# A change to a kernel

A Trainium2 kernel in raw Bass for eight cores. Each change is traced through the code before it is run; then its result is given, and at the end why.

## The inputs

From the reference program:

~~~python
kernel_name = 'mk_sandwich_d1_jaxref_1024_4cd6b0'
def setup_inputs(seed: int = 0):
    np.random.seed(seed)
    _w = jnp.asarray
    def _L0_attn_setup():
        import jax, jax.numpy as jnp
        import numpy as np
        B, N, QD = (4, 4096, 1024)
        HEADS, DIM_HEAD = (8, 64)
        HID = HEADS * DIM_HEAD
        SCALE = DIM_HEAD ** (-0.5)
        key = jax.random.key(seed)
        ks = jax.random.split(key, 6)
        s_in = 1.0 / np.sqrt(QD)
        s_h = 1.0 / np.sqrt(HID)
        return {'x': jax.random.normal(ks[0], (B, N, QD), dtype=jnp.float32), 'Wq': jax.random.uniform(ks[1], (QD, HID), jnp.float32, -s_in, s_in), 'Wk': jax.random.uniform(ks[2], (QD, HID), jnp.float32, -s_in, s_in), 'Wv': jax.random.uniform(ks[3], (QD, HID), jnp.float32, -s_in, s_in), 'Wo': jax.random.uniform(ks[4], (HID, QD), jnp.float32, -s_h, s_h), 'bo': jax.random.uniform(ks[5], (QD,), jnp.float32, -s_h, s_h)}
    _L0_attn_in = _L0_attn_setup()
    def _L0_ffn_setup():
        import jax, jax.numpy as jnp
        import numpy as np
        TOP_K = 2
        key = jax.random.key(seed)
        ks = jax.random.split(key, 8)
        B, S, D = (2, 2048, 1024)
        N_r, N_s = (16, 2)
        u = jax.random.normal(ks[0], (B, S, D), dtype=jnp.float32)
        centroids = jax.random.normal(ks[1], (N_r, D), dtype=jnp.float32)
        expert_biases = jnp.zeros((N_r,), dtype=jnp.float32)
        Wr = jax.random.normal(ks[2], (N_r, D, D), dtype=jnp.float32) * (1.0 / np.sqrt(D))
        br = jax.random.normal(ks[3], (N_r, D), dtype=jnp.float32) * 0.01
        Ws = jax.random.normal(ks[4], (N_s, D, D), dtype=jnp.float32) * (1.0 / np.sqrt(D))
        bs = jax.random.normal(ks[5], (N_s, D), dtype=jnp.float32) * 0.01
        return {'u': u, 'centroids': centroids, 'expert_biases': expert_biases, 'Wr': Wr, 'br': br, 'Ws': Ws, 'bs': bs}
    _L0_ffn_in = _L0_ffn_setup()
    _d = {
        "L0_attn_x": _L0_attn_in["x"],
        "L0_attn_Wq": _L0_attn_in["Wq"],
        "L0_attn_Wk": _L0_attn_in["Wk"],
        "L0_attn_Wv": _L0_attn_in["Wv"],
        "L0_attn_Wo": _L0_attn_in["Wo"],
        "L0_attn_bo": _L0_attn_in["bo"],
        "L0_ffn_centroids": _L0_ffn_in["centroids"],
        "L0_ffn_expert_biases": _L0_ffn_in["expert_biases"],
        "L0_ffn_Wr": _L0_ffn_in["Wr"],
        "L0_ffn_br": _L0_ffn_in["br"],
        "L0_ffn_Ws": _L0_ffn_in["Ws"],
        "L0_ffn_bs": _L0_ffn_in["bs"],
    }
    _x0 = _d["L0_attn_x"]
    _d["L0_attn_x"] = jax.random.normal(jax.random.fold_in(jax.random.key(seed), 1), (8, 4096, 1024), dtype=_x0.dtype)
    del _x0
    return _d
~~~

## The kernel

This version passes the check below. Parts that the changes do not touch are left out, as marked.

~~~python
from contextlib import contextmanager
import numpy as np
import ml_dtypes
import concourse.bass as bass
import concourse.mybir as mybir
from concourse.bass_utils import run_bass_kernel_spmd
F32 = mybir.dt.float32
BF16 = mybir.dt.bfloat16
U32 = mybir.dt.uint32
I32 = mybir.dt.int32
AF = mybir.ActivationFunctionType
ALU = mybir.AluOpType
AX = mybir.AxisListType
N_CORES = 8
NTOK = 4096
D = 1024
P = 128
NT = NTOK // P
NG = NT // 4
HEADS = 8
DH = 64
HID = 512
SCALE = DH ** -0.5
NE = 16
NSH = 2
EPS = 1e-5
# ... lines 27 to 33 stand in the diff
        self.lists = {k: [] for k in "PVAGS"}
        self.count = {}
        self.token = {}
# ... lines 37 to 39 left out
    def put(self, eng, key, fn, chan=None, n=1):
        chan, step = (chan, 16 * n) if chan else (eng, 1)
        self.count[chan] = self.count.get(chan, 0) + step
        assert key not in self.token, key
        self.token[key] = (chan, self.count[chan])
        self.lists[eng].append((fn, chan, step))
    def wait(self, e, *key):
        chan, value = self.token[key]
        mark = (self.now, chan)
        if self.seen.get(mark, 0) < value:
            self.seen[mark] = value
            e.wait_ge(self.sem[chan], value)
# ... lines 52 to 64 left out
    for reg, (c, _) in zip(regs, cols):
# ... lines 66 to 75 left out
def build_nc():
# ... lines 77 to 84 left out
    bo = ext("bo", [P, D])
    cen = ext("cen", [P, 8 * NE])
    ebi = ext("ebi", [P, NE])
    wr = ext("wr", [NE, P, WSZ])
    ws = ext("ws", [NSH, P, WSZ])
    brr = ext("brr", [NE, D])
    bss = ext("bss", [NSH, D])
# ... lines 92 to 98 left out
    wbf = internal("wbf", [NE + 1, P, WSZ], BF16)
    ud = internal("ud", [NTOK, D], BF16)
    lst = internal("lst", [NBLK * P, 2], BF16)
    yr = internal("yr", [2 * NTOK, D], F32)
    gtd = internal("gtd", [NE + NSH, NTOK], BF16)
    size = 212736
    base, _ = nc.bump_sbuf(size, "left", align_bytes=128)
    AT = nc.alloc_sbuf_tensor_at
    def at(name, shape, dt, off):
        return AT(name, shape, dt, offset=base + off)
    XH = 0
    WB = 131072
    V8 = WB + 3 * 16384
    CN = V8 + 8192
    xh = [at(f"xh{t}", [P, D], F32, XH + t * 4096) for t in range(NT)]
    cur = [CN]
    def const(name, shape, dt):
        n = int(np.prod(shape[1:])) * (2 if dt == BF16 else 4)
        t = at(name, shape, dt, cur[0])
        cur[0] += (n + 31) // 32 * 32
        return t
    sq = const("sq", [P, 4 * P], BF16)
    eye = sq[:, 0:P]
    upper = sq[:, P:2 * P]
    ones = sq[:, 2 * P:3 * P]
    rows3 = sq[:, 3 * P:4 * P]
    ct = const("ct", [P, 8 * NE], BF16)
    ebr = const("ebr", [P, NE], F32)
    cst = const("cst", [P, 80], F32)
    iota16 = cst[:, 0:16]
    ebase = cst[:, 16:32]
# ... lines 130 to 136 left out
    gate = const("gate", [P, 2 * NT], F32)
    cA = const("cA", [P, NT], F32)
    nm2 = const("nm2", [P, NT], F32)
    rs2 = const("rs2", [P, NT], F32)
# ... lines 141 to 152 left out
    ssb = const("ssb", [P, 4], F32)
# ... lines 154 to 159 stand in the diff
    mx = const("mx", [P, 32], F32)
# ... lines 161 to 165 left out
    Mc = const("Mc", [P, 80], BF16)
    M4 = const("M4", [P, 64], BF16)
# ... lines 168 to 173 left out
    TM = (cur[0] + 127) // 128 * 128
    assert TM + 17408 <= size, TM
    OV = RES * 4096
# ... lines 177 to 186 left out
    Mb = at("Mb", [P, 4 * D], BF16, V8)
    qs = [at(f"qs{i}", [P, HID], F32, TM + i * 2048) for i in range(2)]
    qe = [at(f"qe{i}", [P, HID], F32, TM + 4096 + i * 2048) for i in range(2)]
    qn = [at(f"qn{i}", [P, HID], BF16, TM + 8192 + i * 1024) for i in range(2)]
    Esb = at("Esb", [P, 512], F32, TM + 10240)
# ... lines 192 to 198 stand in the diff
    uT = [at(f"uT{i}", [P, D], BF16, TM + i * 2048) for i in range(2)]
    wsa = at("wsa", [P, D], F32, TM + 4096)
    wsb = at("wsb", [P, D], F32, TM + 8192)
    wsc = at("wsc", [P, D], BF16, TM + 12288)
    gts = at("gts", [NE, 512], BF16, TM + 16384)
# ... lines 204 to 219 stand in the diff
    pa = [PA(f"pa{i}", [P, 1024], F32) for i in range(2)]
    pm = [pa[0][:, 0:512], pa[0][:, 512:1024], pa[1][:, 0:512], pa[1][:, 512:1024]]
    pT = [PA(f"pT{i}", [P, 1024], BF16) for i in range(2)]
# ... lines 223 to 228 stand in the diff
    class Ring:
# ... lines 230 to 236 left out
        def bank(self, key):
            return self.users[key][0]
# ... lines 239 to 242 left out
    rT = Ring(2)
# ... lines 244 to 253 stand in the diff
            e.memset(Mc[:], 0.0)
# ... lines 255 to 262 left out
    def X(t):
        def f(e):
            if t >= RES + 4:
                wait(e, "H", t - 4)
            if t >= 8:
                wait(e, "X", t - 8)
            return [e.dma_start(out=xt(t)[:], in_=xin[t * P:(t + 1) * P, :])]
        put("S", ("X", t), f, f"d_x{t % 8}")
# ... lines 271 to 296 left out
        def f(e):
            wait(e, "RS", g)
            if t >= 2:
                wait(e, "TH", t - 2)
            return e.tensor_scalar(hb[t % 2][:], xt(t)[:], ag[g % 2][:, 2 * i:2 * i + 1],
                                   rs[g % 2][:, i:i + 1], ALU.subtract, ALU.mult)
        put("V", ("H", t), f)
    def TH(t):
        key = ("TH", t)
# ... lines 306 to 318 left out
        def f(e):
            wait(e, "TH", t)
            if g >= 2:
                wait(e, "Q", 4 * (g - 2) + 3)
            o = hT[g % 2][:].rearrange("p (k n) -> p k n", k=8)[:, :, i * P:(i + 1) * P]
            return e.copy(o, pT[rT.bank(("TH", t))][:].rearrange("p (k n) -> p k n", k=8))
        put("A", ("EH", t), f)
    def K(g, c):
        key = ("K", g, c)
# ... lines 328 to 372 left out
        def f(e):
            wait(e, "TK", g, 3)
            if g >= 1:
                wait(e, "E", g - 1)
            return e.copy(ek[h][:], pK[h])
# ... lines 378 to 380 left out
        key = ("V", t)
# ... lines 382 to 393 left out
        def f(e):
            wait(e, "V", t)
            if t >= 4:
                wait(e, "E", t // 4 - 1)
            return e.copy(vb[t % 4][:], pm[rM.bank(("V", t))])
        put("A", ("EV", t), f)
    def E(g):
        key = ("E", g)
# ... lines 402 to 416 left out
        def f(e):
            wait(e, "DK", g)
            wait(e, "EU", g - 1)
            return e.activation(alk[:], dmk[:], AF.Exp)
# ... lines 421 to 439 left out
        key = ("Q", t)
# ... lines 441 to 465 left out
        def f(e):
            wait(e, "QS", t)
            if t >= 2:
                wait(e, "QN", t - 2)
            return e.activation(qe[t % 2][:], qs[t % 2][:], AF.Exp)
        put("A", ("QE", t), f)
    def QR(t):
        def f(e):
            wait(e, "QE", t)
            if t >= 2:
                wait(e, "QN", t - 2)
            e.tensor_reduce(qsm[t % 2][:].rearrange("p (h o) -> p h o", o=1), heads(qe[t % 2][:]), AX.X, ALU.add)
            e.drain()
            return e.reciprocal(rq[t % 2][:], qsm[t % 2][:])
        put("V", ("QR", t), f)
    def QN(t):
        def f(e):
            wait(e, "QR", t)
            if t >= 2:
                wait(e, "TQ", t - 2)
            return e.tensor_tensor(heads(qn[t % 2][:]), heads(qe[t % 2][:]), over(rq[t % 2][:]), ALU.mult)
        put("G", ("QN", t), f)
    def TQ(t):
        key = ("TQ", t)
        rT.take(key, ("EQ", t))
        def f(e):
            wait(e, "QN", t)
            rT.free(e, key)
            for c in range(4):
                m = e.transpose(pT[rT.bank(key)][:, c * P:(c + 1) * P], qn[t % 2][:, c * P:(c + 1) * P], eye)
            return m
        put("P", key, f)
    def EQ(t):
        def f(e):
# ... lines 500 to 515 stand in the diff
        for t in range(4):
# ... lines 517 to 535 stand in the diff
                QR(p[3])
# ... lines 537 to 539 left out
            KM(g, 0)
# ... lines 541 to 546 stand in the diff
            if n:
                ST(n[1])
            KM(g, 1)
# ... lines 550 to 561 stand in the diff
                ST(n[3])
# ... lines 563 to 567 left out
            if g:
# ... lines 569 to 596 stand in the diff
                TH(n[3])
# ... lines 598 to 619 stand in the diff
            EQ(t[1])
# ... lines 621 to 624 left out
        QR(t)
# ... lines 626 to 641 stand in the diff
            e.drain()
            for c in range(4):
                for h in range(2):
                    r = slice(h * DH, (h + 1) * DH)
                    k = slice(c * P + h * DH, c * P + (h + 1) * DH)
# ... lines 647 to 652 stand in the diff
            wait(e, "CX")
            rT.free(e, key)
            for c in range(4):
                m = e.transpose(pT[rT.bank(key)][:, c * P:(c + 1) * P], ctx[:, c * P:(c + 1) * P], eye)
# ... lines 657 to 662 stand in the diff
                rM.take(mk, ("ME", c, o))
# ... lines 664 to 669 left out
                put("P", mk, mm)
# ... lines 671 to 679 stand in the diff
            e.drain()
            e.tensor_tensor(bof[:], bof[:], bo3[:], ALU.subtract)
            e.drain()
            e.tensor_copy(bo3[32:64, :], bof[32:64, :])
            e.tensor_copy(bo3[64:96, :], bof[64:96, :])
            e.drain()
            e.tensor_tensor(bof[64:96, :], bof[64:96, :], bo3[64:96, :], ALU.subtract)
            e.drain()
            return e.tensor_copy(bo3[64:96, :], bof[64:96, :])
# ... lines 689 to 704 stand in the diff
                wait(e, "Y", t - 2)
# ... lines 706 to 713 left out
    def S1(t):
        def f(e):
            wait(e, "W", t)
            if t >= 2:
                wait(e, "R1", t - 2)
# ... lines 719 to 724 left out
    def R1(t):
        def f(e):
            wait(e, "S1", t)
            if t >= 2:
                wait(e, "Y", t - 2)
            e.activation(lv[t % 2][:, 0:1], ag[t % 2][:, 1:2], AF.Ln, bias=epsc[:])
            e.drain()
            return e.activation(rs[t % 2][:, 0:1], lv[t % 2][:, 0:1], AF.Exp, scale=-0.5)
        put("A", ("R1", t), f)
    def Y(t):
        def f(e):
# ... lines 736 to 739 left out
            e.scalar_tensor_tensor(xh[t][:], pa[t % 2][:], rs[t % 2][:, 0:1], xh[t][:], ALU.mult, ALU.add,
                                   accum_out=sml[t % 2][:, 0:1])
# ... lines 742 to 744 left out
    def SQ(t):
# ... lines 746 to 756 left out
    def U(t):
        def f(e):
            wait(e, "SQ", t)
            return e.tensor_scalar(ub[t % 8][:], xh[t][:], nm2[:, t:t + 1], rs2[:, t:t + 1], ALU.add, ALU.mult)
        put("V", ("U", t), f)
    def TU(t):
        key = ("TU", t)
        rT.take(key, ("EU2", t))
        def f(e):
            wait(e, "U", t)
            rT.free(e, key)
            for k in range(8):
                m = e.transpose(pT[rT.bank(key)][:, k * P:(k + 1) * P], ub[t % 8][:, k * P:(k + 1) * P], eye)
            return m
        put("P", key, f)
    def EU2(t):
        def f(e):
            wait(e, "TU", t)
            if t >= 2:
                wait(e, "SC", t - 2)
            return e.copy(uT[t % 2][:], pT[rT.bank(("TU", t))][:])
        put("A", ("EU2", t), f)
    def SC(t):
        b, i = divmod(t, 4)
        def f(e):
            wait(e, "EU2", t)
            if t == 0:
# ... lines 784 to 790 stand in the diff
            return m
        put("P", ("SC", t), f)
    def g4(ap):
        return ap.rearrange("p (i c) -> p i c", i=4)
    def bc(ap):
        return ap.rearrange("p (i o) -> p i o", o=1).to_broadcast([P, 4, 16])
    def bt(ap):
        return ap.rearrange("p (o c) -> p o c", o=1).to_broadcast([P, 4, 16])
    def RA(b):
        def f(e):
            wait(e, "SC", 4 * b + 3)
            if b == 0:
                wait(e, "ebr")
# ... lines 804 to 819 left out
        def f(e):
            wait(e, "RA", b)
            if b >= 1:
                wait(e, "RB", b - 1)
            return e.activation(e4[:], d4[:], AF.Exp)
        put("A", ("RX", b), f)
    def RB(b):
        def f(e):
# ... lines 828 to 842 left out
            e.drain()
# ... lines 844 to 847 left out
            e.drain()
            for i in range(4):
                m = e.tensor_tensor(Mc[:, 16 * (i + 1):16 * (i + 2)], Mc[:, 16 * i:16 * (i + 1)],
                                    M4[:, 16 * i:16 * (i + 1)], ALU.add)
                e.drain()
            e.tensor_tensor(g4(rt1[:]), g4(oh[0][:]), bc(gate[:, 8 * b:8 * b + 4]), ALU.mult)
            e.tensor_tensor(g4(rt2[:]), g4(oh[1][:]), bc(gate[:, 8 * b + 4:8 * b + 8]), ALU.mult)
            e.drain()
            return e.tensor_tensor(Gb[:], rt1[:], rt2[:], ALU.add)
        put("V", ("RB", b), f)
# ... lines 858 to 865 stand in the diff
        rT.take(key, ("EG", b))
        def f(e):
            wait(e, "RB", b)
            rT.free(e, key)
            for i in range(4):
                m = e.transpose(pT[rT.bank(key)][0:NE, i * P:(i + 1) * P], Gb[:, i * 16:(i + 1) * 16], eye)
            return m
        put("P", key, f)
    def EG(b):
        def f(e):
            wait(e, "TG", b)
            if b >= 1:
                wait(e, "GD", b - 1)
            return e.copy(gts[:], pT[rT.bank(("TG", b))][0:NE, 0:512])
# ... lines 880 to 883 left out
        put("S", ("GD", b), g, "d_gd")
# ... lines 885 to 891 stand in the diff
            e.drain()
            e.tensor_reduce(posf[:, 0:4].rearrange("p (i o) -> p i o", o=1), g4(rt1[:]), AX.X, ALU.add)
            e.tensor_reduce(posf[:, 4:8].rearrange("p (i o) -> p i o", o=1), g4(rt2[:]), AX.X, ALU.add)
            e.drain()
            return e.tensor_copy(pos[:, 8 * b:8 * b + 8], posf[:])
        put("V", ("RC", b), f)
    def UO(t):
        def f(e):
            wait(e, "U", t)
            return [e.dma_start(out=ud[t * P:(t + 1) * P, :], in_=ub[t % 8][:])]
        put("S", ("UO", t), f, f"d_u{t % 8}")
    def SCAT(b):
        def f(e):
            wait(e, "RC", b)
# ... lines 906 to 911 left out
                bounds_check=last_row[0], oob_is_err=False) for k in range(2) for i in range(4)]
# ... lines 913 to 983 stand in the diff
        T = s4[:, 16:32]
        S = s4[:, 32:48]
        A = s4[:, 48:64]
        B = d4[:, 0:16]
        ohx = d4[:, 16:32]
# ... lines 989 to 1003 stand in the diff
            e.tensor_tensor(big.rearrange("p (a c) -> p a c", a=16),
# ... lines 1005 to 1054 left out
        key = ("TL",)
        rT.take(key, ("TX",))
        def tl(e):
            wait(e, "LI")
            rT.free(e, key)
            l2 = lt[:].rearrange("p (c d) -> p c d", d=2)
            for d in range(2):
# ... lines 1062 to 1067 stand in the diff
            dr = e.drain
# ... lines 1069 to 1076 left out
            return e.tensor_tensor(uidx[:], low[:], big[:, 0:80], ALU.add)
# ... lines 1078 to 1084 stand in the diff
                for t in range(NT - 8, NT):
                    wait(e, "UO", t)
# ... lines 1087 to 1100 stand in the diff
                return [e.dma_start(out=wfull[:, bass.ds(off, WSZ)],
                                    in_=wbf[bass.ds(exp, 1), :, :].rearrange("a p c -> (a p) c"), cond=new)]
        put("S", ("LD", j), f, f"d_ld{j % 4}")
    def XG(j):
        def f(e):
            if j == 0:
                wait(e, "TX")
# ... lines 1108 to 1120 stand in the diff
        def f(e):
# ... lines 1122 to 1128 stand in the diff
        def f(e):
            wait(e, "TX2", j)
            if j == 0:
                wait(e, "TX")
            if j >= 2:
                wait(e, "MM2", j - 2)
# ... lines 1135 to 1139 left out
    def MM2(j):
        def f(e, o):
            wait(e, "EX", j)
            if o == 0:
                if j < 3:
                    wait(e, "LD0", j)
# ... lines 1146 to 1153 left out
        def f0(e):
            f(e, 0)
            with from_table(nc, e, "PE", tabi, j, ((0, 2 * WSZ),)) as (off,):
                for o in range(2):
# ... lines 1158 to 1162 left out
                    if o == 0:
                        m.then_inc(Q.sem["P"], 1)
# ... lines 1165 to 1167 left out
        put("P", ("MM2", j), f0)
# ... lines 1169 to 1175 stand in the diff
                return e.copy(ro[j % 3][:, s], pa[j % 2][:, s])
            return e.tensor_copy(ro[j % 3][:, s], pa[j % 2][:, s])
        put("A" if o == 0 else "V", ("EO", j, o), f)
    def YS(j):
        def f(e):
            wait(e, "EO", j, 0)
            wait(e, "EO", j, 1)
            return [e.indirect_dma_start(
                out=yr[:], out_offset=bass.IndirectOffsetOnAxis(ap=yidx[:, j:j + 1], axis=0),
# ... lines 1185 to 1205 stand in the diff
            MM2(j)
            EO(j, 0)
            EO(j, 1)
# ... lines 1209 to 1214 stand in the diff
                wait(e, "YS", NSLOT - 1)
                wait(e, "YS", NSLOT - 2)
                wait(e, "YS", NSLOT - 3)
            if t >= 2:
                wait(e, "TS", t - 2)
            return e.tensor_scalar(ub2[t % 2][:], xh[t][:], nm2[:, t:t + 1], rs2[:, t:t + 1], ALU.add, ALU.mult)
        put("V", ("UR", t), f)
    def TS(t):
        key = ("TS", t)
        rT.take(key, ("ES", t))
        def f(e):
            wait(e, "UR", t)
            rT.free(e, key)
            for k in range(8):
                m = e.transpose(pT[rT.bank(key)][:, k * P:(k + 1) * P], ub2[t % 2][:, k * P:(k + 1) * P], eye)
            return m
        put("P", key, f)
# ... lines 1232 to 1247 stand in the diff
                wait(e, "BSX")
                wait(e, "EO", NSLOT - 1, 0)
                wait(e, "EO", NSLOT - 1, 1)
            if t >= 2:
                wait(e, "C1", t - 2)
            for o in range(2):
# ... lines 1254 to 1294 stand in the diff
        put("V", ("C3", t), h)
    def RF(t):
# ... lines 1297 to 1325 stand in the diff
        put("G", ("O", t), g)
        def h(e):
            wait(e, "O", t)
            return [e.dma_start(out=out[t * P:(t + 1) * P, :], in_=zo[t % 2][:])]
        put("S", ("OUT", t), h, f"d_o{t % 2}")
    def last_pass():
        def gtx_f(e):
            wait(e, "GD", NG - 1)
# ... lines 1334 to 1365 stand in the diff
            wait(e, "OUT", NT - 1)
            return e.drain()
# ... lines 1368 to 1370 left out
        def f(e):
            wait(e, "set")
            return e.memset(hv[:], 0.5)
# ... lines 1374 to 1386 left out
    for name in Q.count:
        Q.sem[name] = nc.alloc_semaphore("s_" + name)
    with nc.Block() as block:
        @block.sync
        def _(e):
            Q.emit("S", e)
        @block.gpsimd
        def _(e):
# ... lines 1395 to 1399 left out
        def _(e):
            Q.emit("P", e)
        @block.vector
        def _(e):
# ... lines 1404 to 1460 left out
~~~

## The check

Each version is built for the chip and then run in the instruction-level simulator with its race detector on. The run must end, and the outputs must be finite and agree with the reference within bounds. A version can fail by a data race, a semaphore race, a deadlock, NaN or inf, wrong values, a read of memory that it has not written, or a refusal by the build. The simulator fills memory that was never written with NaN and refuses most reads of bytes that still belong to an earlier tile.

## Change 1, to the kernel above

~~~diff
--- before.py
+++ after.py
@@ -27,7 +27,8 @@
 CAP = NTOK // P
 NBLK = (NE + 2) * CAP
 NSLOT = 2 * NTOK // P + NE - 1
-RES = 20
+RES = 16
+NCH = (NE - 3) * 8
 WSZ = 8 * D
 class Queues:
     def __init__(self):
@@ -154,6 +155,7 @@
     nqm = [const(f"nqm{i}", [P, 8], F32) for i in range(2)]
     qsm = [const(f"qsm{i}", [P, 8], F32) for i in range(2)]
     rq = [const(f"rq{i}", [P, 8], F32) for i in range(2)]
+    fb = [const(f"fb{i}", [P, 4], F32) for i in range(2)]
     sml = [const(f"sml{i}", [P, 16], F32) for i in range(2)]
     RO = cur[0]
     s4 = const("s4", [P, 64], F32)
@@ -192,7 +194,9 @@
     ctx = at("ctx", [P, 512], BF16, TM + 12288)
     ctxT = at("ctxT", [P, 512], BF16, TM + 13312)
     bo3 = at("bo3", [P, D], BF16, TM + 14336)
-    bof = at("bof", [P, D], F32, OV + 16384)
+    bof = at("bof", [P, D], F32, WB + 32768)
+    fst = [at(f"fst{i}", [P, D], F32, OV + 49152 + i * 4096) for i in range(3)]
+    bst = [at(f"bst{i}", [P, D], BF16, OV + 61440 + i * 2048) for i in range(2)]
     qT = [at(f"qT{t}", [P, HID], BF16, WB + (t * 1024 if t < 16 else 32768 + (t - 16) * 1024))
           for t in range(NT)]
     ub = [at(f"ub{i}", [P, D], BF16, WB + 16384 + i * 2048) for i in range(8)]
@@ -204,16 +208,15 @@
     uidx = at("uidx", [P, 80], U32, TM + 16384)
     yidx = at("yidx", [P, 80], U32, TM + 16704)
     wfull = at("wfull", [P, 3 * WSZ], BF16, WB)
-    xs = [at(f"xs{i}", [P, D], BF16, V8 + i * 2048) for i in range(3)]
+    xs = [at(f"xs{i}", [P, D], BF16, V8 + i * 2048) for i in range(4)]
     xsT = [at(f"xsT{i}", [P, D], BF16, TM + i * 2048) for i in range(2)]
     ro = [at(f"ro{i}", [P, D], F32, TM + 4096 + i * 4096) for i in range(3)]
-    r1 = [at(f"r1_{i}", [P, D], F32, WB + i * 4096) for i in range(3)]
-    r2 = [at(f"r2_{i}", [P, D], F32, WB + 32768 + i * 4096) for i in range(3)]
+    rr = [at(f"rr{i}", [P, D], F32, WB + (i * 4096 if i < 4 else 32768)) for i in range(5)]
+    zo = [at(f"zo{i}", [P, D], F32, WB + 36864 + i * 4096) for i in range(2)]
+    uT2 = [at(f"uT2_{i}", [P, D], BF16, WB + 45056 + i * 2048) for i in range(2)]
     gtx = at("gtx", [NE + NSH, NTOK], BF16, V8)
-    acc = [at(f"acc{i}", [P, D], F32, TM + i * 4096) for i in range(2)]
-    ub2 = [at(f"ub2_{i}", [P, D], BF16, TM + 8192 + i * 2048) for i in range(2)]
-    uT2 = [at(f"uT2_{i}", [P, D], BF16, TM + 12288 + i * 2048) for i in range(2)]
-    zo = [at(f"zo{i}", [P, D], F32, WB + (12288 if i == 0 else 45056)) for i in range(2)]
+    acc = [at(f"acc{i}", [P, D], F32, TM + i * 4096) for i in range(3)]
+    ub2 = [at(f"ub2_{i}", [P, D], BF16, TM + 12288 + i * 2048) for i in range(2)]
     brx = at("brx", [NE + NSH, D], BF16, RO)
     assert TM + 17408 <= size, (TM, size)
     PA = nc.alloc_psum_tensor
@@ -223,6 +226,7 @@
     pkf = PA("pkf", [P, 1024], F32)
     pK = [pkf[:, i * 512:(i + 1) * 512].bitcast(BF16) for i in range(2)]
     psr = pkf[:, 0:512]
+    prk = pkf[:, 512:1024]
     last_row = []
     Q = Queues()
     put, wait = Q.put, Q.wait
@@ -244,10 +248,15 @@
     rM = Ring(4)
     def setup():
         put("S", ("sq",), lambda e: [e.dma_start(out=sq[:], in_=sq_in[:])], "d_sq")
+        for t in range(4):
+            X(t)
         put("S", ("cst",), lambda e: [e.dma_start(out=cst[:], in_=cst_in[:])], "d_cst")
         put("S", ("ent",), lambda e: [e.dma_start(out=ent[:], in_=ent_in[:])], "d_ent")
+        put("S", ("ebr",), lambda e: [e.dma_start(out=ebr[:], in_=ebi[:])], "d_ebr")
+        for t in range(4, 8):
+            X(t)
+        put("S", ("bof",), lambda e: [e.dma_start(out=bof[:], in_=bo[:])], "d_bof")
         put("S", ("lst",), lambda e: [e.dma_start(out=lst[:], in_=blank[:])], "d_lst")
-        put("S", ("ebr",), lambda e: [e.dma_start(out=ebr[:], in_=ebi[:])], "d_ebr")
         def v0(e):
             e.memset(epsc[:], EPS)
             e.memset(ones16[:], 1.0)
@@ -500,16 +509,46 @@
             wait(e, "TQ", t)
             return e.copy(qT[t][:], pT[rT.bank(("TQ", t))][:, 0:512])
         put("A", ("EQ", t), f)
-    def prep(m):
-        def f(e):
-            if m >= 2:
-                wait(e, "V" if m < 12 else "W", (m - 2) // 2 * 4 + 3 if m < 12 else 4 * (m - 12) + 2)
-            return [e.dma_start(out=wbf[m].rearrange("p (a c) -> (p a) c", a=8),
-                                in_=wr[m].rearrange("p (a c) -> (p a) c", a=8))]
-        put("G", ("prep", m), f, f"d_p{m % 4}")
+    def chunk(n):
+        return wr[3 + n // 8][:, n % 8 * D:(n % 8 + 1) * D], wbf[3 + n // 8][:, n % 8 * D:(n % 8 + 1) * D]
+    def PL(n):
+        def f(e):
+            if n >= 3:
+                wait(e, "PX", n - 3)
+            return [e.dma_start(out=fst[n % 3][:], in_=chunk(n)[0])]
+        put("S", ("PL", n), f, f"d_pl{n % 3}")
+    def PX(n):
+        def f(e):
+            wait(e, "PL", n)
+            if n >= 2:
+                wait(e, "PS", n - 2)
+            if n % 2:
+                return e.tensor_copy(bst[n % 2][:], fst[n % 3][:])
+            return e.copy(bst[n % 2][:], fst[n % 3][:])
+        put("G" if n % 2 else "A", ("PX", n), f)
+    def PS(n):
+        def f(e):
+            wait(e, "PX", n)
+            return [e.dma_start(out=chunk(n)[1], in_=bst[n % 2][:])]
+        put("S", ("PS", n), f, f"d_ps{n % 2}")
+    todo = [0]
+    def prep():
+        n = todo[0]
+        todo[0] += 1
+        if n == 0:
+            PL(0)
+            PL(1)
+        if n + 2 < NCH:
+            PL(n + 2)
+        PX(n)
+        if n:
+            PS(n - 1)
+        if n == NCH - 1:
+            PS(n)
+    def X4(g, i):
+        if 4 * g + 8 + i < NT:
+            X(4 * g + 8 + i)
     def first_pass():
-        for t in range(16):
-            X(t)
         for t in range(4):
             ST(t)
         RS(0)
@@ -517,19 +556,11 @@
             H(t)
             TH(t)
             EH(t)
-        prep(0)
-        prep(1)
+        B3()
         for g in range(NG):
             n = [4 * g + 4 + i for i in range(4)] if g + 1 < NG else []
             p = [4 * g - 4 + i for i in range(4)] if g else []
             t = [4 * g + i for i in range(4)]
-            for i in range(4):
-                if 16 + 4 * g + i < NT:
-                    X(16 + 4 * g + i)
-            if g >= 1:
-                for m in range(2 + (g - 1) * 2, 2 + g * 2):
-                    if m < 12:
-                        prep(m)
             K(g, 0)
             if p:
                 TQ(p[2])
@@ -541,6 +572,7 @@
             if p:
                 EQ(p[2])
             KE(g, 0)
+            prep()
             K(g, 1)
             if p:
                 TQ(p[3])
@@ -550,12 +582,14 @@
             if p:
                 EQ(p[3])
             KE(g, 1)
+            prep()
             K(g, 2)
             TK(g, 0)
             if n:
                 ST(n[2])
             KM(g, 2)
             KE(g, 2)
+            prep()
             K(g, 3)
             TK(g, 1)
             if n:
@@ -569,28 +603,37 @@
                 AL(g)
             if n:
                 H(n[0])
+            X4(g, 0)
             EV(t[0])
+            prep()
             V(t[1])
             TK(g, 3)
             if n:
                 H(n[1])
                 TH(n[0])
+            X4(g, 1)
             EK(g, 0)
             EK(g, 1)
             if n:
                 EH(n[0])
             EV(t[1])
+            prep()
             V(t[2])
             if n:
                 TH(n[1])
                 H(n[2])
                 EH(n[1])
+            X4(g, 2)
+            if g == NG - 1:
+                WO()
             EV(t[2])
+            prep()
             V(t[3])
             if n:
                 TH(n[2])
                 H(n[3])
                 EH(n[2])
+            X4(g, 3)
             EV(t[3])
             QQ(t[0])
             if n:
@@ -598,22 +641,29 @@
                 EH(n[3])
             QS(t[0])
             QE(t[0])
+            prep()
             QQ(t[1])
             E(g)
             QS(t[1])
             QR(t[0])
             QN(t[0])
             QE(t[1])
+            prep()
             QQ(t[2])
             TQ(t[0])
             EU(g)
+            if g == NG - 1:
+                CX()
             QS(t[2])
             QR(t[1])
             QN(t[1])
             EQ(t[0])
             QE(t[2])
+            prep()
             QQ(t[3])
             TQ(t[1])
+            if g == NG - 1:
+                TC()
             QS(t[3])
             QR(t[2])
             QN(t[2])
@@ -626,16 +676,12 @@
         QN(t)
         TQ(t)
         EQ(t)
-    def middle():
-        def bof_f(e):
-            wait(e, "E", NG - 1)
-            wait(e, "Q", NT - 1)
-            return [e.dma_start(out=bof[:], in_=bo[:])]
-        put("S", ("bof",), bof_f, "d_bof")
+    def WO():
         def wo_f(e):
             wait(e, "K", NG - 1, 3)
             return [e.dma_start(out=wob[:], in_=wo[:])]
         put("G", ("wo",), wo_f, "d_wo")
+    def CX():
         def cx(e):
             e.drain()
             e.reciprocal(ssb[:], ssb[:])
@@ -647,6 +693,7 @@
                     m = e.tensor_scalar(ctx[r, k], Esb[r, k], ssb[r, c:c + 1], None, ALU.mult)
             return m
         put("V", ("CX",), cx)
+    def TC():
         key = ("TC",)
         rT.take(key, ("EC",))
         def tc(e):
@@ -657,6 +704,7 @@
             return m
         put("P", key, tc)
         put("V", ("EC",), lambda e: (wait(e, "TC"), e.tensor_copy(ctxT[:], pT[rT.bank(key)][:, 0:512]))[-1])
+    def middle():
         for c in range(4):
             for o in range(2):
                 mk = ("MM", c, o)
@@ -671,9 +719,12 @@
                 def me(e, c=c, o=o, mk=mk):
                     wait(e, *mk)
                     wait(e, "V", NT - 1)
-                    return e.tensor_scalar(Mb[:, c * D + o * 512:c * D + (o + 1) * 512], pm[rM.bank(mk)],
-                                           SCALE, None, ALU.mult)
-                put("V", ("ME", c, o), me)
+                    dst = Mb[:, c * D + o * 512:c * D + (o + 1) * 512]
+                    if o:
+                        return e.tensor_scalar(dst, pm[rM.bank(mk)], SCALE, None, ALU.mult)
+                    return e.activation(dst, pm[rM.bank(mk)], AF.Copy, scale=SCALE)
+                put("V" if o else "A", ("ME", c, o), me)
+    def B3():
         def b3(e):
             wait(e, "bof")
             e.tensor_copy(bo3[:], bof[:])
@@ -689,16 +740,17 @@
         put("V", ("B3",), b3)
     def X2(t):
         def f(e):
-            wait(e, "E", NG - 1)
-            wait(e, "B3")
-            if t >= RES + 4:
-                wait(e, "X2", t - 4)
+            wait(e, "Q", NT - 1)
+            if t >= RES + 12:
+                wait(e, "PS", NCH - 1)
+                wait(e, "PS", NCH - 2)
             return [e.dma_start(out=xh[t][:], in_=xin[t * P:(t + 1) * P, :])]
         put("S", ("X2", t), f, f"d_xx{t % 4}")
     def W(t):
         def f(e):
             wait(e, "EQ", t)
             if t == 0:
+                wait(e, "ME", 3, 0)
                 wait(e, "ME", 3, 1)
                 wait(e, "B3")
             if t >= 2:
@@ -784,7 +836,6 @@
                 wait(e, "ct")
             if b >= 1 and i == 0:
                 wait(e, "RA", b - 1)
-                wait(e, "RC", b - 1)
             for k in range(8):
                 m = e.matmul(psr[:, i * 16:(i + 1) * 16], uT[t % 2][:, k * P:(k + 1) * P],
                              ct[:, k * NE:(k + 1) * NE], start=(k == 0), stop=(k == 7))
@@ -858,8 +909,10 @@
     def RK(b):
         def f(e):
             wait(e, "RB", b)
-            e.matmul(psr[:, 64:128], upper, M4[:], start=True, stop=False)
-            return e.matmul(psr[:, 64:128], ones, Mc[:, 0:64], start=False, stop=True)
+            if b >= 1:
+                wait(e, "RC", b - 1)
+            e.matmul(prk[:, 0:64], upper, M4[:], start=True, stop=False)
+            return e.matmul(prk[:, 0:64], ones, Mc[:, 0:64], start=False, stop=True)
         put("P", ("RK", b), f)
     def TG(b):
         key = ("TG", b)
@@ -885,7 +938,7 @@
     def RC(b):
         def f(e):
             wait(e, "RK", b)
-            e.tensor_tensor(g4(s4[:]), g4(psr[:, 64:128]), bt(ebase), ALU.add)
+            e.tensor_tensor(g4(s4[:]), g4(prk[:, 0:64]), bt(ebase), ALU.add)
             e.drain()
             e.tensor_tensor(rt1[:], s4[:], oh[0][:], ALU.mult)
             e.tensor_tensor(rt2[:], s4[:], oh[1][:], ALU.mult)
@@ -913,71 +966,87 @@
         put("G", ("SCAT", b), f, f"d_sc{b % 2}", 8)
     def WS(k):
         def la(e):
-            if k == 0:
+            if k >= 1:
+                wait(e, "WSD", k - 1)
+            else:
+                wait(e, "B3")
+                wait(e, "ME", 3, 0)
                 wait(e, "ME", 3, 1)
-                wait(e, "B3")
-            if k >= 1:
-                wait(e, "WSC", k - 1)
-            return [e.dma_start(out=wsa[:], in_=ws[0][:, k * D:(k + 1) * D])]
-        put("S", ("WSA", k), la, "d_wsa")
-        def lb(e):
-            return [e.dma_start(out=wsb[:], in_=ws[1][:, k * D:(k + 1) * D])]
-        put("S", ("WSB", k), lb, "d_wsb")
+            return [e.dma_start(out=o[:], in_=ws[i][:, k * D:(k + 1) * D]) for i, o in enumerate((wsa, wsb))]
+        put("S", ("WSA", k), la, "d_wsa", 2)
         def ad(e):
             wait(e, "WSA", k)
-            wait(e, "WSB", k)
-            return e.tensor_tensor(wsa[:], wsa[:], wsb[:], ALU.add)
-        put("G", ("WSD", k), ad)
-        def sc(e):
-            wait(e, "WSD", k)
             if k >= 1:
                 wait(e, "WSO", k - 1)
-            return e.tensor_scalar(wsc[:], wsa[:], 0.5, None, ALU.mult)
-        put("G", ("WSC", k), sc)
+            return e.tensor_tensor(wsc[:], wsa[:], wsb[:], ALU.add)
+        put("G", ("WSD", k), ad)
+    def WSO(k):
         def st(e):
-            wait(e, "WSC", k)
+            wait(e, "WSD", k)
             return [e.dma_start(out=wbf[NE][:, k * D:(k + 1) * D], in_=wsc[:])]
         put("S", ("WSO", k), st, "d_wso")
     def second_pass():
-        for t in range(RES, NT):
-            X2(t)
         W(0)
-        W(1)
-        S1(0)
-        R1(0)
-        for t in range(NT + 3):
-            if t + 1 < NT:
-                S1(t + 1)
-                R1(t + 1)
-            if t < NT:
-                Y(t)
-                SQ(t)
-            if t + 2 < NT:
-                W(t + 2)
-            if 1 <= t <= NT:
-                U(t - 1)
-                UO(t - 1)
-                TU(t - 1)
-                EU2(t - 1)
-            if 2 <= t <= NT + 1:
-                SC(t - 2)
-                if (t - 2) % 4 == 3:
-                    b = (t - 2) // 4
+        for s in range(NT + 6):
+            if 0 <= s - 3 < NT:
+                TU(s - 3)
+            if s + 1 < NT:
+                W(s + 1)
+            if 0 <= s - 3 < NT:
+                EU2(s - 3)
+            if s < NT:
+                S1(s)
+                R1(s)
+            if 0 <= s - 1 < NT:
+                Y(s - 1)
+                SQ(s - 1)
+            if 0 <= s - 2 < NT:
+                U(s - 2)
+                UO(s - 2)
+            if 0 <= s - 3 < NT:
+                SC(s - 3)
+            b, i = divmod(s - 7, 4)
+            if 0 <= b < NG:
+                if i == 0:
                     RA(b)
                     RX(b)
+                if i == 1:
                     RB(b)
                     RK(b)
                     TG(b)
                     EG(b)
+                if i == 2:
                     RC(b)
-                    if b < 8:
-                        WS(b)
-                    if b < 4:
-                        prep(12 + b)
                     SCAT(b)
+            if RES + s < RES + 12:
+                X2(RES + s)
+            for _ in range(2 if s % 2 else 1):
+                if todo[0] < NCH:
+                    prep()
+                    if todo[0] == NCH:
+                        for t in range(RES + 12, NT):
+                            X2(t)
+                        fill = [s]
+            if todo[0] == NCH and s > fill[0] and (s - fill[0]) % 2 == 1:
+                k = (s - fill[0]) // 2
+                if 1 <= k <= 8:
+                    WSO(k - 1)
+                if k < 8:
+                    WS(k)
+            if s == 20:
+                LD0(0)
+            if s == NT + 1:
+                LD0(2)
+        b = NG - 1
+        RC(b) if ("RC", b) not in Q.token else None
+        for k in range(8):
+            if ("WSA", k) not in Q.token:
+                WS(k)
+            if ("WSO", k) not in Q.token:
+                WSO(k)
     def tables():
         def cn(e):
-            wait(e, "RC", NG - 1)
+            wait(e, "RB", NG - 1)
             return e.matmul(psr[:, 128:144], ones, Mc[:, 64:80], start=True, stop=True)
         put("P", ("CN",), cn)
         n16 = s4[:, 0:16]
@@ -989,15 +1058,13 @@
         tmp = d4[:, 32:48]
         sc = [e4[:, i:i + 1] for i in range(24)]
         big = xsT[0][:].bitcast(F32)
-        lt = at("lt", [P, 2 * P], BF16, TM + 4096)
-        hi = at("hi", [P, 80], F32, TM + 4608)
-        low = at("low", [P, 80], F32, TM + 5120)
-        tf = at("tf", [P, 8], F32, TM + 5632)
+        lt = at("lt", [P, 2 * P], BF16, TM + 14336)
+        hi = at("hi", [P, 80], F32, TM + 14848)
+        low = at("low", [P, 80], F32, TM + 15168)
+        tf = at("tf", [P, 8], F32, TM + 15488)
         def tb(e):
             wait(e, "CN")
             wait(e, "SC", NT - 1)
-            wait(e, "WSC", 7)
-            wait(e, "WSO", 7)
             dr = e.drain
             e.tensor_copy(n16, psr[:, 128:144])
             dr()
@@ -1062,6 +1129,12 @@
                 m = e.transpose(pT[rT.bank(key)][:, d * 80:(d + 1) * 80], l2[0:80, :, d], eye[0:80, 0:80])
             return m
         put("P", key, tl)
+        def xz(e):
+            e.memset(xs[0][:], 0.0)
+            e.memset(xs[1][:], 0.0)
+            e.memset(xs[2][:], 0.0)
+            return e.memset(xs[3][:], 0.0)
+        put("V", ("XZ",), xz)
         def tx(e):
             wait(e, "TL")
             wait(e, "GD", NG - 1)
@@ -1078,7 +1151,6 @@
         put("V", ("TX",), tx)
     def LD0(n):
         def f(e):
-            wait(e, "prep", n)
             if n == 0:
                 wait(e, "W", 15)
             if n == 1:
@@ -1087,14 +1159,14 @@
                     wait(e, "TU", t)
             if n == 2:
                 wait(e, "W", NT - 1)
-            return [e.dma_start(out=wfull[:, n * WSZ:(n + 1) * WSZ], in_=wbf[n])]
-        put("S", ("LD0", n), f, f"d_l0{n}")
+            return [e.dma_start(out=wfull[:, n * WSZ:(n + 1) * WSZ], in_=wr[n])]
+        put("G", ("LD0", n), f, f"d_l0{n}")
     def LD(j):
         def f(e):
             if j == 1:
                 wait(e, "TB")
-                for m in range(12, NE):
-                    wait(e, "prep", m)
+                wait(e, "PS", NCH - 2)
+                wait(e, "PS", NCH - 1)
                 wait(e, "WSO", 7)
             wait(e, "MM2", j - 1)
             with from_table(nc, e, "SP", tabi, j, ((1, NE), (2, 2 * WSZ), (3, 1))) as (exp, off, new):
@@ -1108,13 +1180,13 @@
                 wait(e, "XZ")
                 for t in range(NT - 8, NT):
                     wait(e, "UO", t)
-            if j >= 3:
-                wait(e, "TX2", j - 3)
+            if j >= 4:
+                wait(e, "TX2", j - 4)
             return [e.indirect_dma_start(
-                out=xs[j % 3][:], out_offset=None, in_=ud[:],
+                out=xs[j % 4][:], out_offset=None, in_=ud[:],
                 in_offset=bass.IndirectOffsetOnAxis(ap=uidx[:, j:j + 1], axis=0),
                 bounds_check=last_row[2], oob_is_err=False)]
-        put("G", ("XG", j), f, f"d_xg{j % 3}")
+        put("G", ("XG", j), f, f"d_xg{j % 4}")
     def TX2(j):
         key = ("TX2", j)
         rT.take(key, ("EX", j))
@@ -1122,7 +1194,7 @@
             wait(e, "XG", j)
             rT.free(e, key)
             for k in range(8):
-                m = e.transpose(pT[rT.bank(key)][:, k * P:(k + 1) * P], xs[j % 3][:, k * P:(k + 1) * P], eye)
+                m = e.transpose(pT[rT.bank(key)][:, k * P:(k + 1) * P], xs[j % 4][:, k * P:(k + 1) * P], eye)
             return m
         put("P", key, f)
     def EX(j):
@@ -1169,7 +1241,10 @@
     def EO(j, o):
         def f(e):
             wait(e, "MM1" if o == 0 else "MM2", j)
-            if j >= 3:
+            if j < 3:
+                wait(e, "WSO", 7)
+                wait(e, "TX")
+            else:
                 wait(e, "YS", j - 3)
             s = slice(o * 512, (o + 1) * 512)
             if o == 0:
@@ -1185,21 +1260,15 @@
                 in_=ro[j % 3][:], in_offset=None, bounds_check=last_row[3], oob_is_err=False)]
         put("G", ("YS", j), f, f"d_ys{j % 3}")
     def experts():
-        for n in range(3):
-            LD0(n)
-        def xz(e):
-            wait(e, "W", NT - 1)
-            e.memset(xs[0][:], 0.0)
-            e.memset(xs[1][:], 0.0)
-            return e.memset(xs[2][:], 0.0)
-        put("V", ("XZ",), xz)
-        XG(0)
-        XG(1)
+        LD0(1)
+        for j in range(3):
+            XG(j)
+        BR()
         TX2(0)
         EX(0)
         for j in range(NSLOT):
-            if j + 2 < NSLOT:
-                XG(j + 2)
+            if j + 3 < NSLOT:
+                XG(j + 3)
             if j + 1 < NSLOT:
                 TX2(j + 1)
                 EX(j + 1)
@@ -1209,6 +1278,16 @@
             YS(j)
             if j + 1 < NSLOT:
                 LD(j + 1)
+    def BR():
+        def brx_f(e):
+            wait(e, "TX")
+            return [e.dma_start(out=brx[0:NE, :], in_=brr[:])]
+        put("G", ("BRX",), brx_f, "d_brx")
+        put("G", ("BSX",), lambda e: [e.dma_start(out=brx[NE:NE + NSH, :], in_=bss[:])], "d_bsx")
+    def slots_done(e):
+        for j in range(NSLOT - 4, NSLOT):
+            wait(e, "LD", j)
+        wait(e, "MM2", NSLOT - 1)
     def UR(t):
         def f(e):
             if t == 0:
@@ -1232,16 +1311,16 @@
     def ES(t):
         def f(e):
             wait(e, "TS", t)
+            if t == 0:
+                slots_done(e)
             if t >= 2:
                 wait(e, "SH", t - 2)
-            return e.copy(uT2[t % 2][:], pT[rT.bank(("TS", t))][:])
+            return e.activation(uT2[t % 2][:], pT[rT.bank(("TS", t))][:], AF.Copy, scale=0.5)
         put("A", ("ES", t), f)
     def SH(t):
         def f(e):
             wait(e, "ES", t)
             if t == 0:
-                for j in range(NSLOT - 3, NSLOT):
-                    wait(e, "LD", j)
                 wait(e, "GTX")
                 wait(e, "GTH")
                 wait(e, "BRX")
@@ -1254,41 +1333,42 @@
                 b = pa[t % 2][:, o * 512:(o + 1) * 512]
                 e.matmul(b, gtx[:, t * P:(t + 1) * P], brx[:, o * 512:(o + 1) * 512], start=True, stop=False)
                 for k in range(8):
-                    m = e.matmul(b, uT2[t % 2][:, k * P:(k + 1) * P], wfull[:, WSZ + k * D + o * 512:WSZ + k * D + (o + 1) * 512],
+                    m = e.matmul(b, uT2[t % 2][:, k * P:(k + 1) * P],
+                                 wfull[:, WSZ + k * D + o * 512:WSZ + k * D + (o + 1) * 512],
                                  start=False, stop=(k == 7))
             return m
         put("P", ("SH", t), f)
-    def RG(t):
-        b, i = divmod(t, 4)
-        def f(e):
-            if t == 0:
+    def RG(t, k):
+        n = 2 * t + k
+        def f(e):
+            if n == 0:
+                slots_done(e)
                 for j in range(NSLOT - 3, NSLOT):
                     wait(e, "YS", j)
-                    wait(e, "LD", j)
-                wait(e, "MM2", NSLOT - 1)
+            if n >= 5:
+                wait(e, "C2" if (n - 5) % 2 else "C1", (n - 5) // 2)
+            return [e.dma_start(out=rr[n % 5][:], in_=yr[k * NTOK + t * P:k * NTOK + (t + 1) * P, :])]
+        put("S", ("RG", t, k), f, f"d_rg{n % 5}")
+    def CC(t):
+        b, i = divmod(t, 4)
+        a = acc[t % 3]
+        def f(e):
+            wait(e, "SH", t)
+            wait(e, "RG", t, 0)
             if t >= 3:
-                wait(e, "C2", t - 3)
-            return [e.dma_start(out=o[t % 3][:], in_=yr[k * NTOK + t * P:k * NTOK + (t + 1) * P, :])
-                    for k, o in enumerate((r1, r2))]
-        put("S", ("RG", t), f, f"d_rg{t % 3}", 2)
-    def C1(t):
-        b, i = divmod(t, 4)
-        def f(e):
-            wait(e, "SH", t)
-            wait(e, "RG", t)
-            if t >= 2:
-                wait(e, "Z", t - 2)
-            return e.scalar_tensor_tensor(acc[t % 2][:], r1[t % 3][:], gate[:, 8 * b + i:8 * b + i + 1], pa[t % 2][:],
+                wait(e, "Z", t - 3)
+            return e.scalar_tensor_tensor(a[:], rr[2 * t % 5][:], gate[:, 8 * b + i:8 * b + i + 1], pa[t % 2][:],
                                           ALU.mult, ALU.add)
         put("V", ("C1", t), f)
         def g(e):
-            e.drain()
-            return e.scalar_tensor_tensor(acc[t % 2][:], r2[t % 3][:], gate[:, 8 * b + 4 + i:8 * b + 5 + i],
-                                          acc[t % 2][:], ALU.mult, ALU.add)
+            wait(e, "RG", t, 1)
+            wait(e, "C1", t)
+            return e.scalar_tensor_tensor(a[:], rr[(2 * t + 1) % 5][:], gate[:, 8 * b + 4 + i:8 * b + 5 + i],
+                                          a[:], ALU.mult, ALU.add)
         put("V", ("C2", t), g)
         def h(e):
-            e.drain()
-            e.scalar_tensor_tensor(acc[t % 2][:], xh[t][:], rs2[:, t:t + 1], acc[t % 2][:], ALU.mult, ALU.add,
+            wait(e, "C2", t)
+            e.scalar_tensor_tensor(a[:], xh[t][:], rs2[:, t:t + 1], a[:], ALU.mult, ALU.add,
                                    accum_out=sml[t % 2][:, 0:1])
             e.drain()
             return e.tensor_scalar(sml[t % 2][:, 1:2], sml[t % 2][:, 0:1], -1.0 / D, None, ALU.mult)
@@ -1297,29 +1377,29 @@
         def f(e):
             wait(e, "C3", t)
             s = sml[t % 2]
-            e.activation(pkf[:], acc[t % 2][:], AF.Square, bias=s[:, 1:2], accum_out=s[:, 2:3])
+            e.activation(pkf[:], acc[t % 3][:], AF.Square, bias=s[:, 1:2], accum_out=s[:, 2:3])
             e.drain()
             e.activation(s[:, 3:4], s[:, 2:3], AF.Ln, bias=epsc[:], scale=1.0 / D)
             e.drain()
             return e.activation(s[:, 4:5], s[:, 3:4], AF.Exp, scale=-0.5)
         put("A", ("RF", t), f)
+    def BF(t):
         def g(e):
             wait(e, "RF", t)
             s = sml[t % 2]
-            return e.tensor_scalar(s[:, 5:6], s[:, 1:2], s[:, 4:5], cA[:, t:t + 1], ALU.mult, ALU.subtract)
+            if t >= 2:
+                wait(e, "Z", t - 2)
+            return e.tensor_scalar(fb[t % 2][:, 0:1], s[:, 1:2], s[:, 4:5], cA[:, t:t + 1], ALU.mult, ALU.subtract)
         put("V", ("BF", t), g)
     def Z(t):
         def f(e):
             wait(e, "BF", t)
             if t >= 2:
                 wait(e, "OUT", t - 2)
-            if t == 0:
-                wait(e, "MM2", NSLOT - 1)
-                for j in range(NSLOT - 3, NSLOT):
-                    wait(e, "LD", j)
             s = sml[t % 2]
-            return e.activation(zo[t % 2][:], acc[t % 2][:], AF.Identity, bias=s[:, 5:6], scale=s[:, 4:5])
+            return e.activation(zo[t % 2][:], acc[t % 3][:], AF.Identity, bias=fb[t % 2][:, 0:1], scale=s[:, 4:5])
         put("A", ("Z", t), f)
+    def O(t):
         def g(e):
             wait(e, "Z", t)
             return e.tensor_tensor(zo[t % 2][:], zo[t % 2][:], xh[t][:], ALU.add)
@@ -1334,32 +1414,35 @@
             wait(e, "TX2", NSLOT - 1)
             return [e.dma_start(out=gtx[0:NE, :], in_=gtd[0:NE, :])]
         def gth(e):
-            wait(e, "TX2", NSLOT - 1)
             return [e.dma_start(out=gtx[NE:NE + NSH, :], in_=gtd[NE:NE + NSH, :])]
         put("S", ("GTX",), gtx_f, "d_gtx")
         put("S", ("GTH",), gth, "d_gth")
-        def brx_f(e):
-            for j in range(NSLOT - 3, NSLOT):
-                wait(e, "YS", j)
-            return [e.dma_start(out=brx[0:NE, :], in_=brr[:])]
-        put("G", ("BRX",), brx_f, "d_brx")
-        put("G", ("BSX",), lambda e: [e.dma_start(out=brx[NE:NE + NSH, :], in_=bss[:])], "d_bsx")
-        RG(0)
-        RG(1)
-        UR(0)
-        TS(0)
-        ES(0)
-        for t in range(NT):
-            if t + 2 < NT:
-                RG(t + 2)
-            if t + 1 < NT:
-                UR(t + 1)
-                TS(t + 1)
-                ES(t + 1)
-            SH(t)
-            C1(t)
-            RF(t)
-            Z(t)
+        for t in range(2):
+            RG(t, 0)
+            RG(t, 1)
+            UR(t)
+            TS(t)
+            ES(t)
+        SH(0)
+        UR(2)
+        for s in range(NT + 2):
+            if s + 2 < NT:
+                RG(s + 2, 0)
+                RG(s + 2, 1)
+                TS(s + 2)
+                ES(s + 2)
+            if s + 1 < NT:
+                SH(s + 1)
+            if s < NT:
+                CC(s)
+            if 0 <= s - 1 < NT:
+                RF(s - 1)
+                BF(s - 1)
+            if s + 3 < NT:
+                UR(s + 3)
+            if 0 <= s - 2 < NT:
+                Z(s - 2)
+                O(s - 2)
         def end(e):
             wait(e, "HD")
             wait(e, "OUT", NT - 2)
~~~

### Trace

1. Hunks in order.
- `RES` goes from 20 to 16, and `NCH` = 13*8 = 104 is new.
- `fb` is a new constant. `bof` moves to WB+32768. `fst`/`bst` are new at OV+49152.
- `xs` has 4 slots. `rr` (5), `zo`, `uT2`, `acc` (3) and `ub2` are laid out anew. `prk` is the second bank of `pkf`.
- Setup issues X(0..7) and `bof`. Expert casts become PL/PX/PS chunks. X4 spreads the input loads.
- B3, WO, CX and TC are hoisted out of `middle`. ME is split over A and V.
- X2 has new waits. SC/RK/RC use two banks. WS loses its 0.5 and WSO is split out.
- The second pass is rescheduled. `lt`, `hi`, `low` and `tf` move, and XZ moves into `tables`.
- LD0 casts from `wr` on G. XG goes four deep. EO, BRX, ES, RG, C1..C3, BF, Z and O get new waits or places.

2. Layout. OV = 16*4096 = 65536. `fst` covers 114688..126976 and `bst` 126976..131072, which ends at WB. With `RES` 20 the overlay had 49152 bytes before WB, so its hidden tenants should end where `fst` starts. `fb` adds 64 bytes to the constants; the total depends on hidden lines and is asserted.

3. Does `bof` at WB+32768 collide with `qT[16..19]`? EQ(16) waits TQ(16), which follows QN(16) and QR(16). QR(16) stands on V after B3, and B3 read `bof`. One counter per engine carries the order, so this closes.

4. Chunk pipeline. PL(n) waits PX(n-3), which waited PL(n-3), so `fst[n%3]` and `d_pl{n%3}` are each ordered. PX(n) waits PS(n-2), so `bst` and `d_ps` are ordered too. Even chunks run on A with `e.copy`, odd ones on G, and both stay in SBUF. Counts: 9 calls of `prep()` in each of 8 groups give 72. The second pass does 1, 2, 1, 2..., reaching 30 of its 32 by s=19, 31 at s=20 and 32 at s=21, so `fill` = [21].

5. Is every WS/WSO chunk put? WS(0) is at s=22 and WS(7) at s=36. WSO(6) comes at s=36, and WSO(7) in the closing loop. RC(7) and SCAT(7) fall at s=37, the last trip. No key is missing or doubled. WSD(k) waits WSO(k-1) for `wsc`, and WSA(k) waits WSD(k-1) for the inputs. The dropped 0.5 returns as `scale=0.5` in ES, and the gate/bias matmul has its own operand.

6. Hoisted TC. P runs TQ(t1), TC, and later TQ(t2). EC stands on V after QR(t1), which TQ(t1) needs. TC frees its bank through EQ(t0), already in A's queue. No cycle appears.

7. X2, old form: `wait(e, "E", NG - 1)`, `wait(e, "B3")`, and `if t >= RES + 4: wait(e, "X2", t - 4)`. New form: `wait(e, "Q", NT - 1)`, plus PS waits for `t >= RES + 12`. Two things go: the B3 wait, which stood on V after the ME entries and thereby covered the MM reads of `wob`, and the `t - 4` wait. Where `wob` lies is in left-out lines, so the first loss stays undecided.

8. The second loss concerns the semaphore. The put is still `put("S", ("X2", t), f, f"d_xx{t % 4}")`. X2(16), X2(20), X2(24) and X2(28) share `d_xx0`, with tokens 16, 32, 48 and 64. X2(16) is issued at s=0, X2(20) at s=4 and X2(24) at s=8.

9. Does another wait on S between s=0 and s=4 imply that X2(16) landed? The entries there are PL(n) on PX(n-3), PS(n-1) on PX(n-1), UO(0..2) on U(0..2), and X2(17..19) on Q(31). UO goes back through SQ and Y to tiles 0..2, which are resident `xh`. PX reads only `fst`. None of these chains passes through `xh[16]`. Y(16), which works on `xh[16]`, is put at s=17, long after X2(20) and X2(24).

10. Does the shared S queue order them? In the Trainium skill's DMA page, a transfer raises its semaphore by 16 through separate engine completions, completion is not FIFO per issuing engine, and two transfers in flight on one semaphore can fill each other's count. If nothing else orders them, a wait for `d_xx0 >= 16` can therefore be met by some increments of X2(16) and some of X2(20) or X2(24). The line naming the consumer's wait is left out, but a token for X2(16) is 16 and `Q.wait` emits `wait_ge` with it. X(t) in the same file keeps `wait(e, "X", t - 8)` on its eight channels, the guard X2 now lacks. The suspicion stands.

11. X2(28) adds waits on PS(103) and PS(102). Those cover `fst` and `bst` under `xh[28..31]`.

12. PSUM. RK writes `prk` after RC(b-1), and SC writes `psr` after RA(b-1). CN writes `psr` after RB(7), which follows RA(7) on V. Each bank is ordered.

13. Tables. `lt` at TM+14336 lies over `bo3`. TB waits SC(31), behind W(31) on P, so `bo3` is finished. XZ stands on V after TB, which also covers `Mb` under `xs`. `ro[2]` covers `lt`, and EO for j<3 waits TX and WSO(7).

14. LD0 casts fp32 to bf16 from G, the queue where casting is allowed. `wbf[0..2]` is no longer written; whether LD ever names them depends on hidden table code. BRX now writes at RO after TX only, and which constants lie under its 2048 bytes is partly hidden.

15. Last pass. RG(n) waits C1 or C2 of n-5, so `d_rg{n%5}` is ordered. `acc[t%3]` is guarded by Z(t-3), `fb` by Z(t-2), `pa` by C1(t-2). `sml` column 4 is rewritten by RF(t) after Z(t-2) on A. `zo` and `uT2` lie in the third weight buffer, and ES(0) calls `slots_done`. These close.

16. Weighing. The layout and the new rings hold where printed. The X2 channels likely carry up to three unordered transfers each, on any schedule, because the `t - 4` wait is gone and no wait was found in its place. A semaphore race on `d_xx*` is expected as the first failure. The possible `wob` and `brx` overlaps rank below it, since their lines are unseen.

Verdict before the run: it fails with a semaphore race (chance of passing: 10 in 100).

### Result

The version passed the check. It also gave the right result on a Trainium2 chip.

## Why change 1 passed

A near version failed with a data race:

~~~text
PsumBankConflict: PSUM bank conflict (core 0): PE WRITE(pkf) and the earlier DVE READ(pkf) both use PSUM bank 6, partitions 0-31, and nothing orders them: the earlier instruction is DVE instruction #484 and engine PE is only synchronized with DVE instructions through #482.
Prior Instruction I-17723 : DVE TensorTensor out=[dt.float32@s4_115_set:[[64, 128], [1, 64]]] in=[dt.float32@pkf_set+64:[[1024, 128], [1, 64]], dt.float32@cst_78_set+16:[[80, 128], [0, 4], [1, 16]]] op=AluOpType.add 
[cut]
~~~

From that version to this one:

~~~diff
--- before.py
+++ after.py
@@ -227,4 +227,5 @@
     pK = [pkf[:, i * 512:(i + 1) * 512].bitcast(BF16) for i in range(2)]
     psr = pkf[:, 0:512]
+    prk = pkf[:, 512:1024]
     last_row = []
     Q = Queues()
@@ -911,6 +912,6 @@
             if b >= 1:
                 wait(e, "RC", b - 1)
-            e.matmul(psr[:, 64:128], upper, M4[:], start=True, stop=False)
-            return e.matmul(psr[:, 64:128], ones, Mc[:, 0:64], start=False, stop=True)
+            e.matmul(prk[:, 0:64], upper, M4[:], start=True, stop=False)
+            return e.matmul(prk[:, 0:64], ones, Mc[:, 0:64], start=False, stop=True)
         put("P", ("RK", b), f)
     def TG(b):
@@ -938,5 +939,5 @@
         def f(e):
             wait(e, "RK", b)
-            e.tensor_tensor(g4(s4[:]), g4(psr[:, 64:128]), bt(ebase), ALU.add)
+            e.tensor_tensor(g4(s4[:]), g4(prk[:, 0:64]), bt(ebase), ALU.add)
             e.drain()
             e.tensor_tensor(rt1[:], s4[:], oh[0][:], ALU.mult)
~~~

The easiest place to break is the router's PSUM. The change drops `wait(e, "RC", b - 1)` from SC, and CN now waits only `RB`, so P may write `psr` while RC still reads its ranks. What keeps this right is `prk = pkf[:, 512:1024]`: RK writes and RC reads the other bank, and RK itself has `wait(e, "RC", b - 1)` before rewriting it. SC's remaining wait on `RA` covers the reader of `psr[:, 0:64]`.

The near version kept the ranks in `psr[:, 64:128]`. Its message shows DVE #484, the `s4` add of RC reading `pkf_set+64`, against a PE write in bank 6, with PE synchronized only through #482. The writer is likely SC of a later block, or CN; the message names neither. Disjoint columns do not help. The rule, from the message and the Trainium skill's PSUM page, is that two engines must be ordered per bank and quadrant, not per address.

The trace in hindsight. Step 10 went wrong, and step 16 ranked it first. Step 8 quoted `put("S", ("X2", t), f, f"d_xx{t % 4}")`; from it, steps 10 and 16 took the transfers on one semaphore as unordered, without following PX(74) back to PL(74), a later transfer than X2(16) on the same queue. The run reported nothing. Neither the consumer's wait nor the checker's treatment of DMAs on one queue is printed, so the checker's own reason stays open.

"On any schedule" was also too strong. PL(74) follows X2(16) on S at s=0, and PL(77) at s=2 waits PX(74), which waited for PL(74), all before X2(20) at s=4. The printed placement showed this before the run. Under the DMA page each engine's increment lands only after that engine's earlier writes, so the full count of PL(74), which like X2(16) runs over 128 partitions and all 16 engines, covers X2(16).

Step 12 did reach the deciding place and closed it correctly, though without noting that the removed `RC` waits made `prk` necessary.

To carry over. When a change removes a PE wait on a Vector reader of PSUM and nothing else orders PE after that reader, check that the reader's data now sits in another bank or quadrant and that the writer there keeps the wait. For several DMAs on one semaphore, before calling them unordered, look for a wait that implies the earlier one's full count before the later one is issued, also through a later transfer on the same queue and the same engines.
